# A change to a kernel

A Trainium2 kernel in raw Bass for eight cores. Each change is traced through the code before it is run; then its result is given, and at the end why.

## The inputs

From the reference program:

~~~python
kernel_name = 'mk_xattn_ffn_d2_seqx_r8_9bd6ae'
~~~

The reference program's inputs, by name, type and shape, before any split over the cores:

~~~text
x: float32 [16, 256, 128]
ctx_1024: float32 [16, 1601, 128]
mask_BxSxS2_ik1: int32 [16, 256, 1601]
mask_BxS_ik0: int32 [16, 256]
L0_xattn_Wq: float32 [16, 128, 8]
L0_xattn_bq: float32 [16, 8]
L0_xattn_Wk: float32 [16, 128, 8]
L0_xattn_bk: float32 [16, 8]
L0_xattn_Wv: float32 [16, 128, 8]
L0_xattn_bv: float32 [16, 8]
L0_xattn_Wo: float32 [128, 128]
L0_xattn_bo: float32 [128]
L0_ffn_gate_w: float32 [128, 4]
L0_ffn_gate_b: float32 [4]
L0_ffn_dp_w1: float32 [128, 64]
L0_ffn_dp_b1: float32 [64]
L0_ffn_dp_w2: float32 [64, 1]
L0_ffn_dp_b2: float32 [1]
L0_ffn_ew1: float32 [4, 128, 256]
L0_ffn_eb1: float32 [4, 256]
L0_ffn_ew2: float32 [4, 256, 128]
L0_ffn_eb2: float32 [4, 128]
L1_xattn_Wq: float32 [128, 1024]
L1_xattn_Wkv: float32 [128, 2048]
L1_xattn_Wout: float32 [1024, 128]
L1_xattn_bout: float32 [128]
L1_ffn_Wr: float32 [128, 16]
L1_ffn_Wg: float32 [16, 128, 64]
L1_ffn_Wu: float32 [16, 128, 64]
L1_ffn_Wd: float32 [16, 64, 128]
L1_ffn_Sg: float32 [128, 128]
L1_ffn_Su: float32 [128, 128]
L1_ffn_Sd: float32 [128, 128]
~~~

## The kernel

This version passes the check below. Parts that the changes do not touch are left out, as marked.

~~~python
from contextlib import ExitStack
import numpy as np
import concourse.bass as bass
from concourse import mybir
F32 = mybir.dt.float32
F16 = mybir.dt.float16
BF16 = mybir.dt.bfloat16
I32 = mybir.dt.int32
ALU = mybir.AluOpType
ACT = mybir.ActivationFunctionType
AX = mybir.AxisListType
P = 128
BANK = 512
# ... lines 14 to 19 left out
V_EARLY = 4
# ... lines 21 to 28 left out
class Jobs:
    def __init__(self, order, banks):
        self.banks = banks
        self.place = {job: n for n, (job, _) in enumerate(order)}
        self.who = [who for _, who in order]
        assert len(self.place) == len(order)
    def bank(self, job):
        return self.place[job] % self.banks
    def filled(self, job):
        return self.place[job] + 1
    def emptied(self, job):
        n = self.place[job]
        return self.who[n], self.who[:n + 1].count(self.who[n])
    def free(self, job):
        n = self.place[job] - self.banks
# ... lines 44 to 48 left out
def bring_table(nc, sh, function):
    n = sh.tables_brought
    nc.scalar.activation(sh.unused[:, n:n + 1], sh.ident[:, 0:1], function)
# ... lines 52 to 54 left out
def keep_warm(nc, bank, rows, columns, n):
    for _ in range(n):
        nc.tensor.matmul(bank, rows, columns, start=True, stop=True)
class Layernorm:
    def __init__(self, nc, ctx, sh, tag, split, turned=None, xn=None, x16=None):
        self.nc, self.sh, self.split, self.x16, self.whole = nc, sh, split, x16, x16 is None
# ... lines 61 to 78 left out
        nc, sh = self.nc, self.sh
# ... lines 80 to 90 left out
        nc, sh = self.nc, self.sh
# ... lines 92 to 98 left out
    def tensor(self, pe):
        for t in range(self.sh.TT):
            pe.wait_ge(self.s_xn, t + 1)
            mm = self.nc.tensor.transpose(self.turned[:, t * P:(t + 1) * P], self.xn[:, t, :],
                                          self.sh.ident[:, :])
# ... lines 104 to 108 left out
    def scalar_out(self, act):
        if self.split:
            act.wait_ge(self.s_turned, 1)
            self.nc.scalar.activation(self.x16[0][:, :], self.turned, ACT.Copy).then_inc(self.s_hi, 1)
def cross_attention_0(nc, sh, a, B, SQ):
    ctx_in, mask_in = a["ctx_1024"], a["mask_BxSxS2_ik1"]
    Wq, bq, Wk, bk, Wv, bv, Wo, bo = (a["L0_xattn_" + n] for n in ("Wq", "bq", "Wk", "bk", "Wv", "bv", "Wo", "bo"))
    SK = ctx_in.shape[1]
    H, D, DK = Wq.shape
    G, HG, CP = 4, 4, 4
    KT = tiles(SK)
    NT = len(KT)
    CH = tiles(SK, BANK)
    NC = len(CH)
# ... lines 123 to 126 left out
    assert HG * CP * DK == P and H == G * HG and H * DK == P and QT == 2 and B == 2
    INNER = a["L1_xattn_Wq"].shape[1]
    TB = BANK // P
    SLOTS, SCORES, LAG, PV_LAG, AHEAD = 5, 5, 2, 4, 2
    VALUES_FROM, VALUES_EVERY = NT, 3
# ... lines 132 to 144 stand in the diff
    for c in range(NC):
        place(("ctxT", 1, c), 0, NT - 1 + 2 * c)
        place(("k", 1, c), 0, 2 * NT - 5 + 2 * c)
    place(("wo",), 0, U - 5)
    for g in range(G):
        place(("q", 1, g), 0, 3 * NT - 4 + 3 * g) if g < G - 1 else place(("q", 1, g), 1, 2)
    for c in range(NC):
        place(("mask", 1, c), 0, 3 * NT + 4 * c + 7) if c < 2 else place(("mask", 1, c), 1, 4 * c - 5)
        place(("v", 1, c), 0, 3 * NT + 4 * c + 8) if c < 1 else place(("v", 1, c), 1, 4 * c - 4)
    place(("y", 0), 1, PV_LAG + 2)
    for t in range(NT):
# ... lines 156 to 162 stand in the diff
        return j in lead_in or j[:2] == ("k", 0)
    hi_by = {"act": [j for j in order if j[0] in "qk" and early(j)],
             "dve": [j for j in order if j[0] in "qk" and not early(j)]}
    FILL_PIECES = 4
    pool_fills = [(0, c, i) for c in range(2, NC) for i in range(FILL_PIECES)]
    dve_fills = [(0, 0), (0, 1)] + [(1, c) for c in range(NC)]
    pool_fill_at = {n: x for n, x in enumerate(pool_fills)}
    dve_fill_at = {NT + 17 + 2 * c: (1, c) for c in range(NC)}
# ... lines 171 to 173 left out
    with ExitStack() as ctx:
# ... lines 175 to 178 left out
        def sem(name):
            return ctx.enter_context(nc.semaphore("a0_" + name))
# ... lines 181 to 195 left out
        ctx_rows = sb("ctx_rows", [P, NT, D])
        ctxT = [sb(f"ctxT{b}", [D, SK]) for b in range(B)]
# ... lines 198 to 214 left out
        mask1_i = sb("mask1_i", [P, TT], I32)
        w_e1_in = sb("w_e1_in", list(sh.w_e1[0].shape))
        E0 = sh.b2_rows.shape[1]
        b2_in = sb("b2_in", [1, E0, D])
        b2_low = [sb(f"b2_low{i}", [1, E0, D], BF16) for i in range(2)]
# ... lines 220 to 226 stand in the diff
        bank = [ps(f"bank{i}", [P, BANK]) for i in range(2)]
        ln = Layernorm(nc, ctx, sh, "ln0", split=False, turned=score[SCORES - 1][:, :, :].rearrange("p h q -> p (h q)"),
                       xn=e[0][:, 0:TT * P // SQ, :].rearrange("p h (t d) -> p (h t) d", d=P))
        s_x = sem("x_in")
        s_w_in = [sem(f"weights_in_{i}") for i in range(3)]
# ... lines 232 to 250 left out
        s_wq_rows = sem("wq_rows_written")
        s_b_rows = sem("bias_rows_written")
        s_zero = sem("vn_zeroed")
        s_wide = sem("wo_wide_steps")
        s_id = sem("ident_steps")
# ... lines 256 to 265 stand in the diff
        s_qop = sem("q_op_rows_written")
        s_score = sem("scores_ready")
        s_max = sem("neg_max_ready")
        s_exp = sem("exp_done")
        s_rec = sem("recip_ready")
        s_vn = sem("vn_ready")
# ... lines 272 to 277 left out
        def wait_emptied(eng, job):
            who, count = jobs.emptied(job)
            eng.wait_ge(s_emptied[who], count)
        def wait_filled_in(eng, b, c):
            if (b, c) in dve_fills:
                eng.wait_ge(s_fill["dve"], dve_fills.index((b, c)) + 1)
            else:
                eng.wait_ge(s_fill["pool"], [x[:2] for x in pool_fills].count((b, c)) + [x[:2] for x in pool_fills].index((b, c)))
        def wait_mask(eng, b, c):
            if b == c == 0:
                eng.wait_ge(s_mask0_copied, 1)
# ... lines 289 to 296 stand in the diff
            who = "act" if job in hi_by["act"] else "dve"
            eng.wait_ge(s_hi[who], hi_by[who].index(job) + 1)
        late = []
        def all_partitions(x, n):
            return x.rearrange("(o n) -> o n", o=1).to_broadcast([P, n])
# ... lines 302 to 317 left out
        def _(sp):
            WHOLE = SK // P
            def load_ctx(b):
                sp.dma_start(ctx_rows[:, 0:TB, :], ctx_in[b, 0:BANK, :].rearrange("(t p) d -> p t d", p=P)).then_inc(s_ctx_head, 16)
            def load_ctx_rest(b):
                sp.dma_start(ctx_rows[:, TB:WHOLE, :],
                             ctx_in[b, BANK:WHOLE * P, :].rearrange("(t p) d -> p t d", p=P)).then_inc(s_ctx, 16)
                if SK % P:
                    sp.dma_start(ctx_rows[0:SK % P, WHOLE, :], ctx_in[b, WHOLE * P:SK, :]).then_inc(s_ctx, 16)
            def load_mask(b, part, s):
                m = mask_in[b].rearrange("(t p) s -> p t s", p=P)
                sp.dma_start(mask_i[:, :, part], m[:, :, part]).then_inc(s, 16)
            def place_k(b, g, s0, r, s, copies=range(CP)):
                if b:
                    sp.wait_ge(s_score, 2 * NT * ((b - 1) * G + g + 1))
                for c in copies:
                    sp.dma_start(k_op[g][W * c:W * c + W, s0:s0 + r],
                                 k_parts[c % 2][W * g:W * g + W, s0:s0 + r]).then_inc(s, 16)
            def load_w(i, w):
                sp.dma_start(w_stage[i], w.rearrange("h d k -> h (d k)")).then_inc(s_w_in[i], 16)
            sp.dma_start(sh.resid[:, :, :], a["x"].rearrange("b (q p) d -> p (b q) d", p=P)).then_inc(s_x, 16)
# ... lines 339 to 342 left out
            sp.dma_start(bq_in[:, :], bq.rearrange("(g h) k -> g (h k)", g=G)).then_inc(s_b, 16)
            sp.dma_start(bk_in[:, :], bk.rearrange("(o h) k -> o (h k)", o=1)).then_inc(s_b, 16)
            load_mask(0, slice(0, BANK), s_mask_head)
            load_ctx_rest(0)
            load_mask(0, slice(BANK, 2 * BANK), s_mask_second)
            sp.dma_start(bv_all[:, :], bv.rearrange("(o h) k -> o (h k)", o=1).to_broadcast([P, P])).then_inc(s_bv, 16)
            load_mask(0, slice(2 * BANK, SK), s_mask)
            for n, chunks in enumerate(K0_PLACED):
                last = ("k", 0, chunks[-1])
                s0, r = CH[chunks[0]][0], sum(CH[c][1] for c in chunks)
                wait_hi(sp, last)
                place_k(0, 0, s0, r, s_k0[n], (0, 2))
# ... lines 355 to 361 stand in the diff
            for g in range(1, G):
                place_k(0, g, 0, SK, s_k[g])
            sp.dma_start(wo_in[:, :], Wo).then_inc(s_wo, 16)
            sp.dma_start(bo_all[:, :], all_partitions(bo, P)).then_inc(s_wo, 16)
            for c in range(NC):
                wait_filled_in(sp, 0, c)
            load_mask(1, slice(0, BANK), s_mask_head)
            load_mask(1, slice(BANK, SK), s_mask)
            with nc.allow_non_contiguous_dma(reason="narrow weights, once"):
                for dst, src in late:
                    sp.dma_start(dst, src).then_inc(s_late, 16)
            wait_emptied(sp, ("k", 1, NC - 1))
            for g in range(1, G):
                sp.wait_ge(s_k[g], 16 * CP)
            for g in range(G):
                place_k(1, g, 0, SK, s_k[g])
            sp.wait_ge(s_prep, sh.B2_PREPARED)
            for i in range(2):
                sp.dma_start(sh.b2_rows[i + 1:i + 2, :, :], b2_low[i][:, :, :]).then_inc(s_b2, 16)
            sp.wait_ge(s_b2, 32)
            sp.wait_ge(s_wo, 32)
            sp.wait_ge(s_late, 16 * len(late))
        @block.gpsimd
        def _(pool):
            nc.gpsimd.memset(sh.ident[:, :], 0.0).then_inc(s_id, 1)
            pool.wait_ge(s_id, 1)
            nc.gpsimd.affine_select(out=sh.ident[:, :], in_=sh.ident[:, :], compare_op=ALU.not_equal, fill=1.0,
                                    base=0, pattern=[[-1, P]], channel_multiplier=1).then_inc(s_id, 1)
            pool.wait_ge(s_id, 2)
            nc.gpsimd.tensor_scalar(sh.ident_bf[:, :], sh.ident[:, :], 1.0, 1.0, ALU.mult, ALU.mult).then_inc(s_id, 1)
            def fill_piece(b, c, i):
                s0, r = CH[c]
# ... lines 394 to 406 left out
            def place_q(job):
                _, b, g = job
                wait_emptied(pool, job)
# ... lines 410 to 414 left out
            def scaled_v(n):
                b, u = divmod(n, U)
                g, t = divmod(u, NT)
                r, slot = KT[t][1], n % SLOTS
# ... lines 419 to 459 left out
            def split_ctx(b, c):
                w = slice(CH[c][0], CH[c][0] + CH[c][1])
                return halves([x[:, w] for x in sh.ctx16[b]], ctxT[b][:, w])
            def split_w1(pair, src, k):
                w = slice(k * BANK, (k + 1) * BANK)
# ... lines 465 to 481 left out
            for c in range(NC):
                preparations += split_ctx(0, c)
            preparations += [*b2_parts(), mask_1, ones] + [before(i) for i in range(E0)]
            for c in range(NC):
# ... lines 486 to 488 left out
            for pair, src, scale in ((sh.wk1, wkv1_in[:, 0:INNER], True), (sh.wv1, wkv1_in[:, INNER:], False),
# ... lines 490 to 492 left out
                for k in range(pair is sh.wv1, INNER // BANK):
                    preparations += split_w1(pair, src, k)
            assert len(preparations) <= U
            assert VALUES_FROM > values_ready(NC - 1)
# ... lines 497 to 504 left out
            for n in range(UNITS):
# ... lines 506 to 509 left out
                for job in at[n + 1] if n + 1 < UNITS else []:
                    if job[0] == "q":
                        place_q(job)
                if n == NT:
                    widen_wo()
                if n == U:
                    pool.wait_ge(s_late, 16 * len(late))
                    wait_emptied(pool, ("ctxT", B - 1, NC - 1))
# ... lines 518 to 520 left out
        def _(pe):
            def project(b, groups):
                out = bank[jobs.bank(("y", b))]
# ... lines 524 to 530 left out
            def job(j, groups_done=0):
                if jobs.free(j):
                    who, count = jobs.free(j)
                    pe.wait_ge(s_emptied[who], count)
                bk_ = bank[jobs.bank(j)]
                if j[0] == "ctxT":
                    _, b, c = j
                    pe.wait_ge(*((s_ctx, 16 * CTX_DMAS * (b + 1)) if c else (s_ctx_head, 16 * (b + 1))))
                    for t in range(4 * c, min(4 * c + 4, NT)):
                        r = KT[t][1]
                        mm = nc.tensor.transpose(bk_[:, (t % 4) * P:(t % 4) * P + r], ctx_rows[0:r, t, :],
                                                 sh.ident[0:r, 0:r])
                elif j[0] == "mask":
# ... lines 544 to 546 left out
                    for t in range(4 * c, min(4 * c + 4, NT)):
                        s0, r = KT[t]
# ... lines 549 to 551 left out
                elif j[0] == "q":
# ... lines 553 to 557 left out
                elif j[0] == "kd":
                    _, b, c = j
                    s0, r = CH[c]
                    wait_ctxT(pe, b, c)
                    pe.wait_ge(s_wk_first, 1)
                    mm = nc.tensor.matmul(bk_[:, 0:r], wk_rows[:, :, :].rearrange("d c w -> d (c w)"),
                                          ctxT[b][:, s0:s0 + r], start=True, stop=True)
                elif j[0] == "k":
                    _, b, c = j
                    s0, r = CH[c]
                    wait_ctxT(pe, b, c)
                    pe.wait_ge(s_w[1], 1)
                    mm = nc.tensor.matmul(bk_[:, 0:r], w_in[:, 1, :, :].rearrange("d h k -> d (h k)"),
                                          ctxT[b][:, s0:s0 + r], start=True, stop=True)
                elif j[0] == "v":
# ... lines 573 to 575 left out
                    for t in range(4 * c, min(4 * c + 4, NT)):
                        s0, r = KT[t]
                        mm = nc.tensor.matmul(bk_[0:r, (t % 4) * P:(t % 4 + 1) * P], ctxT[b][:, s0:s0 + r],
                                              w_in[:, 2, :, :].rearrange("p h k -> p (h k)"), start=True, stop=True)
                elif j[0] == "v1":
                    s0, r = KT[j[1]]
                    pe.wait_ge(s_prep, values_ready(j[1] // 4))
                    for i, (x, y) in enumerate(PASSES):
                        mm = nc.tensor.matmul(bk_[0:r, :], sh.ctx16[0][x][:, s0:s0 + r], sh.wv1[y][:, 0:BANK],
                                              start=(i == 0), stop=(i == 2))
                elif j[0] == "wo":
                    pe.wait_ge(s_wide, 1 + G)
                    for g in range(G):
                        mm = nc.tensor.transpose(bk_[:, g * P:(g + 1) * P],
                                                 wo_wide[:, g, :, :].rearrange("p h k -> p (h k)"), sh.ident[:, :])
                elif j[0] == "y":
# ... lines 592 to 594 left out
                mm.then_inc(s_filled, 1)
            def scores(n):
                b, u = divmod(n, U)
                g, t = divmod(u, NT)
                s0, r = KT[t]
                if t == 0:
                    pe.wait_ge(s_qop, HG * (q_jobs.index(("q", b, g)) + 1))
                if b == g == 0 and t in [4 * c for c in K0_DIRECT]:
                    pe.wait_ge(s_kd, t // 4 + 1)
                    wait_emptied(pe, ("kd", 0, t // 4))
                elif b == g == 0 and t in [4 * chunks[0] for chunks in K0_PLACED]:
                    pe.wait_ge(s_k0[[4 * chunks[0] for chunks in K0_PLACED].index(t)], 16 * CP)
                elif t == 0:
# ... lines 608 to 610 left out
                for half in range(2):
# ... lines 612 to 614 left out
                    o = score[w % SCORES][0:r, :, :]
# ... lines 616 to 620 left out
            def pv(n):
                b, u = divmod(n, U)
                g, t = divmod(u, NT)
                r = KT[t][1]
# ... lines 625 to 633 left out
            def turn_w(i):
                pe.wait_ge(s_w_in[i], 16)
                rows = w_stage[i].rearrange("h (d k) -> h k d", k=DK)
                for k in range(DK):
                    mm = nc.tensor.transpose(w_turned[i][:, k * H:(k + 1) * H], rows[:, k, :], sh.ident[0:H, 0:H])
                mm.then_inc(s_w_turned[i], 1)
            def turn_biases():
                pe.wait_ge(s_b_rows, 2)
                nc.tensor.transpose(bias_turned[:, 0:G], bq_rows[:, :, :].rearrange("g c w -> g (c w)"), sh.ident[0:G, 0:G])
                nc.tensor.transpose(bias_turned[:, G:G + 1], bk_rows[:, :, :].rearrange("g c w -> g (c w)"),
                                    sh.ident[0:1, 0:1])
                nc.tensor.transpose(bias_turned[:, G + 1:G + 2], bk_in[:, :], sh.ident[0:1, 0:1]).then_inc(s_b_turned, 1)
            def warm(n):
                keep_warm(nc, attn_acc[:, 1, 0:P], sh.ident_bf[:, :], sh.ident_bf[:, :], n)
            turn_w(1)
            turn_w(0)
            warm(4)
            job(lead_in[0])
# ... lines 652 to 658 stand in the diff
                for q in range(QT):
                    mm = nc.tensor.transpose(mask_turned[:, t * SQ + q * P:t * SQ + (q + 1) * P],
# ... lines 661 to 679 stand in the diff
                for j in at[n]:
                    job(j)
                if n >= PV_LAG:
                    pv(n - PV_LAG)
            for n in range(UNITS - PV_LAG, UNITS):
                pv(n)
                if n == UNITS - PV_LAG:
                    who, count = jobs.free(("y", B - 1))
                    pe.wait_ge(s_emptied[who], count)
                    wait_emptied(pe, ("wo",))
                    project(B - 1, range(G - 1))
            keep_warm(nc, score[0][:, 0, 0:P], sh.ident_bf[:, :], sh.ident_bf[:, :], 10)
            job(("y", B - 1), groups_done=G - 1)
            keep_warm(nc, score[0][:, 0, 0:P], sh.ident_bf[:, :], sh.ident_bf[:, :], 16)
        def bias_of(j):
            return (bq_cols[:, j[2]:j[2] + 1], SQ) if j[0] == "q" else (bk_col, CH[j[2]][1])
        def high_part(j):
            return q_mix[:, :] if j[0] == "q" else k_parts[0][:, CH[j[2]][0]:CH[j[2]][0] + CH[j[2]][1]]
        def target_free(eng, j):
            if j[0] == "q" and q_jobs.index(j):
                eng.wait_ge(s_qop, HG * q_jobs.index(j))
            if j[0] == "k" and j[1]:
                for s in s_k0 + s_k[1:]:
                    eng.wait_ge(s, 16 * CP)
        @block.scalar
        def _(act):
# ... lines 706 to 708 left out
            def repeat_group0(dst, i, scale, s):
                act.wait_ge(s_w_turned[i], 1)
                src = w_turned[i].rearrange("d (k h) -> d h k", k=DK)[:, 0:HG, :]
                nc.scalar.activation(dst.rearrange("d c (h k) -> d c h k", h=HG),
                                     src.unsqueeze(1).to_broadcast([D, CP, HG, DK]), ACT.Copy, scale=scale).then_inc(s, 1)
            def place_w(i):
                act.wait_ge(s_w_turned[i], 1)
                nc.scalar.activation(w_in[:, i, :, :], w_turned[i].rearrange("d (k h) -> d h k", k=DK),
                                     ACT.Copy).then_inc(s_w[i], 1)
            def empty(j):
                if j[0] == "kd":
                    s0, r = CH[j[2]]
                    act.wait_ge(s_filled, jobs.filled(j))
                    act.wait_ge(s_b_cols, 1)
                    nc.scalar.activation(k_op[0][:, s0:s0 + r], bank[jobs.bank(j)][:, 0:r], ACT.Identity,
                                         bias=bk_rep).then_inc(s_kd_hi, 1)
                elif j in hi_by["act"]:
                    act.wait_ge(s_filled, jobs.filled(j))
                    act.wait_ge(s_b_cols, 1)
                    target_free(act, j)
# ... lines 729 to 754 stand in the diff
                if n >= SLOTS:
                    act.wait_ge(s_pv, n - SLOTS + 1)
                for i in range(HG):
                    w = 2 * n + i // 2
                    if i % 2 == 0:
                        act.wait_ge(s_max, w + 1)
                    ex = nc.scalar.activation(e[n % SLOTS][0:r, i, :], score[w % SCORES][0:r, i % 2, :], ACT.Exp,
# ... lines 762 to 766 left out
        @block.vector
        def _(dve):
            dve.wait_ge(s_x, 16)
            for t in range(TT):
                nc.vector.bn_stats(sh.stats[:, t, :], sh.resid[:, t, :]).then_inc(s_stats, 1)
# ... lines 772 to 779 stand in the diff
                    s0, r = CH[j[2]]
                    ins = nc.vector.tensor_copy(ctxT[j[1]][:, s0:s0 + r], bk_[:, 0:r])
                elif j[0] == "mask":
                    _, b, c = j
                    turned = bk_[:, :].bitcast(BF16)
                    lo, hi_ = 4 * c, min(4 * c + 4, NT)
                    r = KT[hi_ - 1][1]
# ... lines 787 to 790 left out
                elif j[0] == "v":
                    _, b, c = j
                    lo, hi_ = 4 * c, min(4 * c + 4, NT)
                    r = KT[hi_ - 1][1]
# ... lines 795 to 799 left out
                elif j[0] == "kd":
                    s0, r = CH[j[2]]
# ... lines 802 to 809 left out
                elif j[0] in "qk":
# ... lines 811 to 819 left out
                    if j[0] == "k":
                        s0, r = CH[j[2]]
# ... lines 822 to 824 left out
                elif j[0] == "v1":
                    r = KT[j[1]][1]
                    ins = nc.vector.tensor_copy(sh.v[0][0:r, j[1], :], bk_[0:r, :])
                elif j[0] == "wo":
                    ins = nc.vector.tensor_copy(wo_T[:, :, :], bk_[:, :].rearrange("p (g d) -> p g d", g=G))
                elif j[0] == "y":
                    ins = nc.vector.tensor_tensor(yb[:, :, :], bk_[:, 0:QT * P].rearrange("p (q d) -> p q d", q=QT),
                                                  bo_all[:, :].unsqueeze(1).to_broadcast([P, QT, P]), ALU.add)
                ins.then_inc(s_emptied[jobs.emptied(j)[0]], 1)
# ... lines 834 to 843 left out
            def fill_chunk(b, c):
                s0, r = CH[c]
                dve.wait_ge(*((s_mask_second, 16) if (b, c) == (0, 1) else
                              (s_mask, 16 * (b + 1)) if c else (s_mask_head, 16 * (b + 1))))
                if b and c == 0:
                    dve.wait_ge(s_filled, jobs.filled(("mask", b - 1, NC - 1)))
                nc.vector.tensor_scalar(fill[:, :, s0:s0 + r], mask_i[:, :, s0:s0 + r], 0.0, MASK_FILL,
                                        ALU.is_equal, ALU.mult).then_inc(s_fill["dve"], 1)
            def maximum(n):
                r = KT[n % U % NT][1]
                for w in (2 * n, 2 * n + 1):
                    dve.wait_ge(s_score, w + 1)
                    nc.vector.tensor_reduce(neg_max[n % SLOTS][0:r, w % 2 * 2:w % 2 * 2 + 2],
                                            score[w % SCORES][0:r, :, :], AX.X, ALU.max,
                                            negate=True).then_inc(s_max, 1)
            def reciprocal(n):
                r, slot = KT[n % U % NT][1], n % SLOTS
# ... lines 861 to 864 left out
            def copy_attn(bg):
                b, g = divmod(bg, G)
                dve.wait_ge(s_pv, (bg + 1) * NT)
                if b:
                    dve.wait_ge(s_filled, jobs.filled(("y", b - 1)))
                nc.vector.tensor_copy(attn[:, g, :], attn_acc[:, g % 2, :]).then_inc(s_att, 1)
            dve.wait_ge(s_id, 2)
            nc.vector.tensor_reduce(head_rows[:, :], sh.ident[:, :].rearrange("p (c h k) -> p h c k", c=CP, h=HG),
                                    AX.XY, ALU.add).then_inc(s_const, 1)
            empty(lead_in[0])
            dve.wait_ge(s_b_turned, 1)
            nc.vector.tensor_copy(bias_cols[:, :], bias_turned).then_inc(s_b_cols, 1)
            ln.vector_out(dve)
            fill_chunk(0, 0)
# ... lines 879 to 885 stand in the diff
                if n >= NT and n % NT == PV_LAG:
                    copy_attn(n // NT - 1)
                if n >= AHEAD:
                    maximum(n)
                if n in dve_fill_at:
                    fill_chunk(*dve_fill_at[n])
                for j in at[n - 1] if n else []:
                    empty(j)
# ... lines 894 to 898 left out
            empty(("y", B - 1))
            dve.wait_ge(s_y, B * (1 + QT))
def moe_ffn_0(nc, sh):
    TT, DH = sh.TT, sh.DH
    D, E, HE = sh.w_e1[0].shape
    HC = HE // P
    N = E * HC
    CH = tiles(sh.ctx16[0][0].shape[1], BANK)
    NC = len(CH)
    assert HC == 2 and TT * P == BANK and TT * (DH + E) <= BANK
    HBANKS, YBANKS, VBANKS = 3, 2, 2
    with ExitStack() as ctx:
        def sb(name, shape, dt=F32):
            return ctx.enter_context(nc.sbuf_tensor("f0_" + name, shape, dt))
        def ps(name):
            return ctx.enter_context(nc.psum_tensor("f0_" + name, [P, BANK], F32))
        def sem(name):
            return ctx.enter_context(nc.semaphore("f0_" + name))
# ... lines 917 to 927 left out
        hid = [sb(f"hid{i}", [P, BANK]) for i in range(N)]
# ... lines 929 to 932 left out
        early = [("k", c) for c in range(NC)] + [("v", t) for t in range(V_EARLY)]
        ebank = [*vbank, *ybank, rbank, *hbank]
        obank = [*vbank, *ybank]
        assert len(early) == len(ebank) and len(obank) == E == NC
# ... lines 937 to 953 left out
        def _(sp):
            pass
        @block.tensor
        def _(pe):
            def project(m):
                if m > NC:
# ... lines 960 to 963 left out
                for i, (x, y) in enumerate(PASSES):
                    if kind == "k":
                        s0, r = CH[n]
                        mm = nc.tensor.matmul(out[:, 0:r], sh.wk1[x][:, 0:P], sh.ctx16[0][y][:, s0:s0 + r],
                                              start=(i == 0), stop=(i == 2))
                    else:
                        mm = nc.tensor.matmul(out[:, :], sh.ctx16[0][x][:, n * P:(n + 1) * P], sh.wv1[y][:, BANK:2 * BANK],
# ... lines 971 to 1004 left out
            for m in range(NC):
                project(m)
            ln.tensor(pe)
            project(NC)
# ... lines 1009 to 1017 left out
            for m in range(NC + 1, len(early)):
                project(m)
        @block.scalar
        def _(act):
            def copy_early(m):
                kind, n = early[m]
                act.wait_ge(s_vfilled, m + 1)
                if kind == "k":
                    s0, r = CH[n]
                    nc.scalar.activation(sh.k[0][0][:, s0:s0 + r], ebank[m][:, 0:r], ACT.Copy,
                                         scale=1.0 / W_SCALE).then_inc(s_khi, 1)
                else:
                    nc.scalar.activation(sh.v[1][:, n, :], ebank[m][:, :], ACT.Copy).then_inc(s_v, 1)
# ... lines 1031 to 1037 left out
            copy_early(NC)
# ... lines 1039 to 1054 left out
            for m in range(NC + 1, len(early)):
                copy_early(m)
        @block.vector
        def _(dve):
            tt, ts, stt = nc.vector.tensor_tensor, nc.vector.tensor_scalar, nc.vector.scalar_tensor_tensor
            def k_low(n):
                s0, r = CH[n]
# ... lines 1062 to 1144 left out
def cross_attention_1(nc, sh, a, B, SQ):
    D, INNER = sh.wq1[0].shape
# ... lines 1147 to 1150 left out
    SK = sh.ctx16[0][0].shape[1]
    KT = tiles(SK)
    NT = len(KT)
    CH = tiles(SK, BANK)
    NC = len(CH)
# ... lines 1156 to 1159 left out
    SLOTS, BANKS, QPAIRS = 4, 4, 4
    TB = BANK // P
    assert 2 * DH == P and B == 2 and QT == 2 and INNER == 2 * BANK and NC == 4 and HP == 8 and K_RING == 4
# ... lines 1163 to 1171 left out
    for n in range(1, PAIRS1):
        b, p = divmod(n, HP)
        extra[max(0, QT * n - 3)].append(("q", b, p))
        for c in range(NC):
            extra[0 if n == 1 else QT * n - 3 + c // 2].append(("k", b, p, c))
    extra[U + 1].append(("y", 0))
    def step(s):
        first, second = ([("t", s - 1, i, c) for c in range(NC)] if 1 <= s <= UNITS else [] for i in range(2))
# ... lines 1180 to 1187 left out
    lead_in = [("v", 0, 1, V_EARLY + n) for n in range(4)] + [("q", 0, 0), ("v", 0, 1, V_EARLY + 4)]
    order = lead_in + [j for todo in steps for j in todo if j[0] in ("t", "v", "k", "q", "pv", "y")]
    def emptier(j):
        if j[0] == "t":
            return "dve" if j[2:] in ((0, 3), (1, 0), (1, 2)) else "act"
        return "act" if j[0] in ("k", "pv") or j in lead_in[:2] else "dve"
    jobs = Jobs([(j, emptier(j)) for j in order], BANKS)
    q_jobs, k_jobs = ([j for j in order if j[0] == kind] for kind in "qk")
    with ExitStack() as ctx:
# ... lines 1197 to 1200 left out
        def sem(name):
            return ctx.enter_context(nc.semaphore("a1_" + name))
        qT = [sb(f"qT{i}", [P, QPAIRS, SQ], F16) for i in range(2)]
        kT, v = sh.k, sh.v
        k_in = [sb(f"k_in{i}", [P, BANK]) for i in range(2)]
# ... lines 1206 to 1214 left out
        gu_pieces = [(i, k, min(TB, PAIRS + 1 - k)) for i in range(2) for k in range(0, PAIRS + 1, TB)]
        w_gu_in = [x[:, 0:2 * BANK].bitcast(F32).rearrange("d (n f) -> d n f", f=P) for x in sh.ctx_space[0]]
        CTX_USED = max(jobs.filled(v_left[-1]), jobs.filled(("k", 0, HP - 1, NC - 1)))
        score = ps("score", [P, NC * BANK])
        bank = [ps(f"bank{i}", [P, BANK]) for i in range(BANKS)]
        x16 = [sh.xnT[:, :].bitcast(F16)[:, i * B * SQ:(i + 1) * B * SQ] for i in range(2)]
        ln = Layernorm(nc, ctx, sh, "ln2", split=True, x16=x16, turned=score[:, 0:BANK],
                       xn=outT[:, 0:TT * P // SQ, :].rearrange("p h q -> p (h q)").rearrange("p (t d) -> p t d", t=TT))
        s_filled = sem("bank_filled")
        s_emptied = {who: sem("bank_emptied_by_" + who) for who in ("act", "dve")}
# ... lines 1225 to 1243 left out
        def taken(i, half):
            return score[:, 2 * BANK * i:2 * BANK * i + (SK - 2 * BANK if half else 2 * BANK)]
        def wait_emptied(eng, job):
            who, count = jobs.emptied(job)
            eng.wait_ge(s_emptied[who], count)
# ... lines 1249 to 1252 left out
        def _(sp):
            with nc.allow_non_contiguous_dma(reason="narrow weights, once"):
                for dst, src in late:
                    sp.dma_start(dst, src).then_inc(s_late, 16)
                sp.wait_ge(s_filled, CTX_USED)
                for m, (i, k, n) in enumerate(gu_pieces):
                    if m >= 2:
                        sp.wait_ge(s_split, m - 1)
                    src = a["L1_ffn_" + ("Sg", "Su")[i]]
                    if k < PAIRS:
                        src = a["L1_ffn_" + ("Wg", "Wu")[i]][2 * k:2 * (k + n)].rearrange("e d f -> d e f")
                        sp.dma_start(w_gu_in[m % 2].rearrange("d n (i f) -> d (n i) f", f=F), src).then_inc(s_gu_in[m % 2], 16)
                    else:
                        sp.dma_start(w_gu_in[m % 2][:, 0, :], src).then_inc(s_gu_in[m % 2], 16)
            sp.wait_ge(s_late, 16 * len(late))
        @block.tensor
        def _(pe):
# ... lines 1270 to 1277 left out
            def job(j):
                if jobs.free(j):
                    who, count = jobs.free(j)
                    pe.wait_ge(s_emptied[who], count)
                bk_ = bank[jobs.bank(j)]
# ... lines 1283 to 1287 left out
                elif j[0] == "k":
                    _, b, p, c = j
                    s0, r = CH[c]
# ... lines 1291 to 1293 left out
                elif j[0] == "v":
                    _, b, half, t = j
                    s0, r = KT[t]
                    w = slice(half * BANK, (half + 1) * BANK)
# ... lines 1298 to 1300 left out
                elif j[0] == "t":
                    _, d, i, c = j
                    pe.wait_ge(s_norm, 2 * d + i + 1)
                    for t in range(4 * c, min(4 * c + 4, NT)):
                        s0, r = KT[t]
                        mm = nc.tensor.transpose(bk_[0:r, (t % 4) * P:(t % 4 + 1) * P],
                                                 e[(2 * d + i) % SLOTS][:, s0:s0 + r], sh.ident[:, :])
                elif j[0] == "pv":
                    _, d = j
                    b, p, q = unit(d)
                    wait_emptied(pe, ("t", d, 1, NC - 2))
                    wait_emptied(pe, ("t", d, 1, NC - 1))
# ... lines 1313 to 1323 left out
                mm.then_inc(s_filled, 1)
# ... lines 1325 to 1369 left out
        def _(act):
            ln.scalar(act)
            ln.scalar_out(act)
            def q_high(j):
                _, b, p = j
                n = b * HP + p
                act.wait_ge(s_filled, jobs.filled(j))
# ... lines 1377 to 1380 left out
            def copy_k(j):
                m, r = k_jobs.index(j), CH[j[3]][1]
                act.wait_ge(s_filled, jobs.filled(j))
                if m >= 2:
                    act.wait_ge(s_k, m - 1)
                nc.scalar.activation(k_in[m % 2][:, 0:r], bank[jobs.bank(j)][:, 0:r], ACT.Copy,
                                     scale=1.0 / W_SCALE).then_inc(s_emptied["act"], 1)
            def copy_turned(j):
                act.wait_ge(s_filled, jobs.filled(j))
                if j[1] >= 2:
                    act.wait_ge(s_filled, jobs.filled(("pv", j[1] - 2)))
                dst, src = turned(j)
                nc.scalar.activation(dst, src, ACT.Copy).then_inc(s_emptied["act"], 1)
# ... lines 1394 to 1399 left out
            def copy_out(d):
                b, p, q = unit(d)
                act.wait_ge(s_filled, jobs.filled(("pv", d)))
                if b:
                    act.wait_ge(s_filled, jobs.filled(("y", b - 1)))
                nc.scalar.activation(outT[:, p, q * P:(q + 1) * P], bank[jobs.bank(("pv", d))][:, 0:P],
                                     ACT.Copy).then_inc(s_emptied["act"], 1)
            for j in lead_in:
                if j[0] == "q":
                    q_high(j)
                elif emptier(j) == "act":
                    act.wait_ge(s_filled, jobs.filled(j))
                    nc.scalar.activation(v[j[2]][:, j[3], :], bank[jobs.bank(j)][:, :],
                                         ACT.Copy).then_inc(s_emptied["act"], 1)
# ... lines 1414 to 1428 left out
        def _(pool):
# ... lines 1430 to 1469 left out
            nc.gpsimd.tensor_scalar(sh.ident16[:, :], sh.ident[:, :], 1.0, 1.0, ALU.mult, ALU.mult).then_inc(s_prep, 1)
# ... lines 1471 to 1482 left out
        def _(dve):
            def empty(j):
                dve.wait_ge(s_filled, jobs.filled(j))
                bk_ = bank[jobs.bank(j)]
                if j[0] == "y":
                    add_to_resid(j[1], bk_)
                elif j[0] == "q":
                    n = j[1] * HP + j[2]
                    dve.wait_ge(s_qhi, n + 1)
                    hi, lo = (x[:, n % QPAIRS, :] for x in qT)
                    nc.vector.scalar_tensor_tensor(out=lo, in0=bk_[:, 0:SQ], scalar=-1.0 / W_SCALE, in1=hi,
                                                   op0=ALU.mult, op1=ALU.subtract).then_inc(s_emptied["dve"], 1)
                elif j[0] == "v":
                    _, b, half, t = j
                    if b:
                        dve.wait_ge(s_filled, jobs.filled(("pv", U // 2 * (half + 1) - 1)))
                    r = KT[t][1]
                    nc.vector.tensor_copy(v[half][0:r, t, :], bk_[0:r, :]).then_inc(s_emptied["dve"], 1)
                else:
                    if j[1] >= 2:
                        dve.wait_ge(s_filled, jobs.filled(("pv", j[1] - 2)))
                    dst, src = turned(j)
                    nc.vector.tensor_copy(dst, src).then_inc(s_emptied["dve"], 1)
            def add_to_resid(b, projected):
                nc.vector.tensor_tensor(yb[:, :, :], projected[:, 0:QT * D].rearrange("p (q d) -> p q d", q=QT),
                                        sh.b_out1[:, :].unsqueeze(1).to_broadcast([P, QT, D]),
                                        ALU.add).then_inc(s_emptied["dve"], 1)
                by_dve = [j for j in order if emptier(j) == "dve"]
                dve.wait_ge(s_emptied["dve"], jobs.emptied(("y", b))[1] if b < B - 1 else len(by_dve) + 1)
# ... lines 1512 to 1516 left out
            def take(d, i, half):
# ... lines 1518 to 1521 left out
                if half == 0 and d >= 2:
                    dve.wait_ge(s_filled, jobs.filled(("t", d - 2, i, NC - 1)))
# ... lines 1524 to 1555 left out
def moe_ffn_1(nc, sh, out):
    TT, E, F = sh.TT, sh.order.shape[1], sh.F
    D = sh.w_gu[0].shape[0]
# ... lines 1559 to 1564 left out
    with ExitStack() as ctx:
# ... lines 1566 to 1569 left out
        def sem(name):
            return ctx.enter_context(nc.semaphore("f1_" + name))
# ... lines 1572 to 1621 left out
        def _(sp):
            tiles_out = out.rearrange("b (q p) d -> p (b q) d", p=P)
            for h in range(2):
                sp.wait_ge(s_total, h + 1)
                sp.dma_start(tiles_out[:, h * HALF:(h + 1) * HALF, :],
                             total[:, h * HALF:(h + 1) * HALF, :]).then_inc(s_stored, 16)
            sp.wait_ge(s_stored, 32)
# ... lines 1629 to 1692 left out
        def _(act):
# ... lines 1694 to 1702 left out
            def high(n):
# ... lines 1704 to 1706 left out
                nc.scalar.activation(hid[n % HIDS][0][:, :], gated[n % WIDE][:, :], ACT.Copy).then_inc(s_hi, 1)
# ... lines 1708 to 1792 left out
def program(nc, a, out):
    B, SQ, D = a["x"].shape
    SK = a["ctx_1024"].shape[1]
# ... lines 1796 to 1803 left out
        sh = Shared()
        sh.TT, sh.DH, sh.F, sh.PAIRS, sh.DIM_HEAD = TT, DH, F, E1 * F // P, 64
        sh.resid = sb("resid", [P, TT, D])
        sh.xnT = sb("xnT", [D, B * SQ])
        sh.stats = sb("stats", [P, TT, 6])
        sh.ident = sb("ident", [P, P])
        sh.unused, sh.tables_brought = sb("unused", [P, 16]), 0
        sh.ident_bf = sb("ident_bf", [P, P], BF16)
        sh.ctx_space = [[sb(f"ctx16_{b}_{i}", [D, SK + SK % 2], F16) for i in range(2)] for b in range(B)]
        sh.ctx16 = [[x[:, 0:SK] for x in pair] for pair in sh.ctx_space]
        sh.wq1, sh.wk1, sh.wv1 = ([sb(f"{x}_{i}", [D, INNER], F16) for i in range(2)] for x in ("wq1", "wk1", "wv1"))
        sh.w_out1 = sb("w_out1", [P, INNER // P, D])
        sh.b_out1 = sb("b_out1", [P, D])
        sh.mask_fill = sb("mask_fill", [P, TT])
        sh.v = [ctx.enter_context(nc.sbuf_tensor("v0", [P, -(-SK // P), INNER // 2], F32, side="right"))]
# ... lines 1819 to 1837 left out
        sh.w_gu = [sb(f"w_gu{i}", [D, 2, sh.PAIRS + 1, P], F16) for i in range(2)]
        sh.w_d = sb("w_d", [P, sh.PAIRS + 1, D])
        sh.w_router1 = sb("w_router1", [D, E1])
        sh.select = sb("select", [P, TT, E1, F], F16)
        sh.order = sb("order", [P, E1])
        sh.ident16 = sb("ident16", [P, P], F16)
# ... lines 1844 to 1862 left out
~~~

## The check

Each version is built for the chip and then run in the instruction-level simulator with its race detector on. The run must end, and the outputs must be finite and agree with the reference within bounds. A version can fail by a data race, a semaphore race, a deadlock, NaN or inf, wrong values, a read of memory that it has not written, or a refusal by the build. The simulator fills memory that was never written with NaN and refuses most reads of bytes that still belong to an earlier tile.

## Change 1, to the kernel above

~~~diff
--- before.py
+++ after.py
@@ -132,13 +132,13 @@
     W = HG * DK
     K0_DIRECT = (0,)
     K0_PLACED = tuple((c,) for c in range(len(K0_DIRECT), NC))
-    lead_in = [("ctxT", 0, 0), ("kd", 0, 0), ("q", 0, 0), ("k", 0, 1)]
+    lead_in = [("ctxT", 0, 0), ("kd", 0, 0), ("q", 0, 0)]
     at = {u: [] for u in range(UNITS)}
     def place(job, b, u):
         at[b * U + u].append(job)
-    for u, job in ((0, ("mask", 0, 1)), (1, ("v", 0, 0)), (2, ("ctxT", 0, 2)), (3, ("k", 0, 2)), (4, ("v", 0, 1)),
-                   (5, ("ctxT", 0, 3)), (6, ("mask", 0, 2)), (7, ("k", 0, 3)), (8, ("k", 0, 0)), (8, ("q", 0, 1)),
-                   (9, ("v", 0, 2)), (10, ("mask", 0, 3)), (11, ("v", 0, 3))):
+    for u, job in ((0, ("k", 0, 1)), (1, ("mask", 0, 1)), (1, ("v", 0, 0)), (3, ("k", 0, 2)), (4, ("v", 0, 1)),
+                   (5, ("mask", 0, 2)), (6, ("k", 0, 0)), (7, ("k", 0, 3)), (7, ("q", 0, 1)), (8, ("v", 0, 2)),
+                   (9, ("mask", 0, 3)), (10, ("v", 0, 3))):
         place(job, 0, u)
     for g in range(2, G):
         place(("q", 0, g), 0, NT * g - 6)
@@ -156,7 +156,7 @@
         place(("v1", t), 1, VALUES_FROM + VALUES_EVERY * t)
     order = lead_in + [j for u in range(UNITS) for j in at[u]] + [("y", B - 1)]
     def emptier(j):
-        return "act" if j[:2] == ("ctxT", 0) and j[2] > 1 else "kd" if j[0] == "kd" else "dve"
+        return "kd" if j[0] == "kd" else "dve"
     jobs = Jobs([(j, emptier(j)) for j in order], 2)
     q_jobs = [j for j in order if j[0] == "q"]
     def early(j):
@@ -220,7 +220,7 @@
         score = [ps(f"score{i}", [P, HG // 2, SQ]) for i in range(SCORES)]
         w_stage = [x[0:H, :, :].rearrange("h a b -> h (a b)") for x in e[2:5]]
         mask_turned = score[SCORES - 1][:, :, :].rearrange("p h q -> p (h q)").bitcast(BF16)
-        ctx1_turned = score[2][:, :, :].rearrange("p h q -> p (h q)")
+        ctx_turned = [None] + [x[:, :, :].rearrange("p h q -> p (h q)") for x in score[0:NC - 1]]
         bias_turned = score[3][:, :, :].rearrange("p h q -> p (h q)")[:, 0:G + 2]
         attn_acc = ps("attn_acc", [P, 2, SQ])
         w_turned = [x[:, :, :].rearrange("p h q -> p (h q)")[:, 0:P] for x in (*score[0:2], attn_acc)]
@@ -256,10 +256,10 @@
         s_fill = {"dve": sem("fill_chunks_by_dve"), "pool": sem("fill_pieces_by_pool")}
         s_mask0 = sem("first_mask_chunk_turned")
         s_mask0_copied = sem("first_mask_chunk_copied")
-        s_ctx1 = sem("second_ctx_chunk_turned")
-        s_ctx1_copied = sem("second_ctx_chunk_copied")
+        s_ctx_turned = sem("first_ctx_rest_turned")
+        s_ctx_copied = sem("first_ctx_rest_copied")
         s_filled = sem("bank_filled")
-        s_emptied = {"dve": sem("bank_emptied_dve"), "act": sem("bank_emptied_act"), "kd": sem("k_direct_lo_ready")}
+        s_emptied = {"dve": sem("bank_emptied_dve"), "kd": sem("k_direct_lo_ready")}
         s_hi = {"act": sem("hi_part_ready_act"), "dve": sem("hi_part_ready_dve")}
         s_k0 = [sem(f"k_placed_group0_{n}") for n in range(len(K0_PLACED))]
         s_k = [sem(f"k_placed_group{g}") for g in range(G)]
@@ -289,8 +289,8 @@
             else:
                 wait_emptied(eng, ("mask", b, c))
         def wait_ctxT(eng, b, c):
-            if (b, c) == (0, 1):
-                eng.wait_ge(s_ctx1_copied, 1)
+            if b == 0 and c:
+                eng.wait_ge(s_ctx_copied, c)
             else:
                 wait_emptied(eng, ("ctxT", b, c))
         def wait_hi(eng, job):
@@ -355,7 +355,7 @@
                 wait_emptied(sp, last)
                 place_k(0, 0, s0, r, s_k0[n], (1, 3))
                 if n == len(K0_PLACED) - 2:
-                    sp.wait_ge(s_filled, jobs.filled(("ctxT", 0, NC - 1)))
+                    sp.wait_ge(s_ctx_turned, NC - 1)
                     load_ctx(1)
                     load_ctx_rest(1)
             wait_emptied(sp, ("k", 0, 0))
@@ -652,7 +652,7 @@
             turn_biases()
             warm(6)
             ln.tensor(pe)
-            for j in lead_in[1:-1]:
+            for j in lead_in[1:]:
                 job(j)
             wait_filled_in(pe, 0, 0)
             for t in range(TB):
@@ -661,19 +661,19 @@
                                              fill[:, q, t * P:(t + 1) * P], sh.ident_bf[:, :])
             mm.then_inc(s_mask0, 1)
             pe.wait_ge(s_ctx, 16 * CTX_DMAS)
-            for t in range(TB, 2 * TB):
-                mm = nc.tensor.transpose(ctx1_turned[:, (t - TB) * P:(t - TB + 1) * P], ctx_rows[:, t, :], sh.ident[:, :])
-            mm.then_inc(s_ctx1, 1)
-            warm(14)
-            job(lead_in[-1])
-            warm(4)
             for i in range(2):
                 pe.wait_ge(s_w[i], 1)
+            for c in range(1, NC):
+                for t in range(TB * c, min(TB * c + TB, NT)):
+                    r = KT[t][1]
+                    mm = nc.tensor.transpose(ctx_turned[c][:, t % TB * P:t % TB * P + r], ctx_rows[0:r, t, :],
+                                             sh.ident[0:r, 0:r])
+                mm.then_inc(s_ctx_turned, 1)
+            turn_w(2)
             pe.wait_ge(s_b_cols, 1)
-            wait_ctxT(pe, 0, 1)
+            wait_ctxT(pe, 0, NC - 1)
             for n in range(AHEAD):
                 scores(n)
-            turn_w(2)
             for n in range(UNITS):
                 if n >= AHEAD:
                     scores(n)
@@ -729,26 +729,21 @@
                     bias, N = bias_of(j)
                     nc.scalar.activation(high_part(j), bank[jobs.bank(j)][:, 0:N], ACT.Identity,
                                          bias=bias).then_inc(s_hi["act"], 1)
-                elif jobs.emptied(j)[0] == "act":
-                    s0, r = CH[j[2]]
-                    act.wait_ge(s_filled, jobs.filled(j))
-                    nc.scalar.activation(ctxT[j[1]][:, s0:s0 + r], bank[jobs.bank(j)][:, 0:r],
-                                         ACT.Copy).then_inc(s_emptied["act"], 1)
             repeat_group0(wk_rows[:, :, :], 1, 1.0, s_wk_first)
             repeat_group0(wq_rows[:, 0, :, :], 0, 0.125, s_wq_first)
             place_w(1)
             place_w(0)
-            for j in lead_in[:-1]:
+            for j in lead_in:
                 empty(j)
             act.wait_ge(s_mask0, 1)
             nc.scalar.activation(fillT[:, 0:TB, :], mask_turned.rearrange("p (t q) -> p t q", q=SQ),
                                  ACT.Copy).then_inc(s_mask0_copied, 1)
-            act.wait_ge(s_ctx1, 1)
-            nc.scalar.activation(ctxT[0][:, BANK:2 * BANK], ctx1_turned, ACT.Copy).then_inc(s_ctx1_copied, 1)
-            empty(lead_in[-1])
+            for c in range(1, NC):
+                s0, r = CH[c]
+                act.wait_ge(s_ctx_turned, c)
+                nc.scalar.activation(ctxT[0][:, s0:s0 + r], ctx_turned[c][:, 0:r], ACT.Copy).then_inc(s_ctx_copied, 1)
+            place_w(2)
             for n in range(UNITS):
-                if n == 1:
-                    place_w(2)
                 for j in at[n - 1] if n else []:
                     empty(j)
                 r = KT[n % U % NT][1]
@@ -772,8 +767,6 @@
             dve.wait_ge(s_stats, TT)
             ln.vector(dve)
             def empty(j):
-                if jobs.emptied(j)[0] == "act":
-                    return
                 bk_ = bank[jobs.bank(j)]
                 dve.wait_ge(s_filled, jobs.filled(j))
                 if j[0] == "ctxT":
@@ -879,7 +872,6 @@
             for j in (("q", 0, 0), ("kd", 0, 0)):
                 empty(j)
             fill_chunk(0, 1)
-            empty(("k", 0, 1))
             for n in range(AHEAD):
                 maximum(n)
             for n in range(UNITS):
~~~

### Trace

1. Hunks in order.
- Job lists: ("k",0,1) leaves `lead_in` for `at[0]`. ("ctxT",0,2) and ("ctxT",0,3) stop being jobs. The mask, k and q jobs move about one unit earlier, and ("k",0,0) now precedes ("k",0,3).
- `emptier`: the "act" owner goes away.
- PSUM: `ctx1_turned` (score[2]) becomes `ctx_turned` = [None, score[0], score[1], score[2]].
- Semaphores: `s_ctx_turned` and `s_ctx_copied` replace the ctx1 pair, and `s_emptied["act"]` is dropped.
- `wait_ctxT`: for b == 0 and c > 0 it waits `s_ctx_copied` >= c.
- SP: the guard of `load_ctx(1)` becomes `s_ctx_turned` >= NC-1.
- PE: `lead_in[1:]`; the `s_w` waits move up; three chunks are turned; `turn_w(2)` precedes the scores; two warms go.
- ACT: three copies, `place_w(2)` before the unit loop, the ctxT branch removed.
- DVE: the early return and the explicit `empty(("k",0,1))` go.

2. Does `ctx_turned` overwrite live PSUM? A score tile is 2 x 256 fp32 = 2 KiB, one bank (QT = 2). `w_turned` uses score[0], score[1] and attn_acc; bias is in score[3]; layernorm and `mask_turned` are in score[4]. PE now runs `pe.wait_ge(s_w[i], 1)` for i = 0, 1 before the first ctx transpose. On ACT, both `repeat_group0` calls precede `place_w(1)` and `place_w(0)`; the Trainium skill's PSUM page calls ScalarE's queue strict FIFO. So every read of `w_turned[0]` and `w_turned[1]` precedes those increments. score[2] has no other printed early user.

3. Could PE and ACT meet in one bank? For c = 1, PE writes score[0] and increments to 1; ACT then reads score[0] while PE writes score[1]. For c = 3, PE writes score[2] and goes on to attn_acc. PE returns to score[0] only in `scores(0)`, after `wait_ctxT(pe, 0, NC - 1)`, which is `s_ctx_copied` >= 3. All three copies are finished. scores(0) and scores(1) take w = 0..3, score[0..3]; score[3] is covered by the `s_b_cols` wait. Mask in score[4] is copied on ACT ahead of the ctx copies. The banks stay apart.

4. Are shapes right? NC is 4 (asserted in cross_attention_1). Chunk c takes tiles 4c up to min(4c+4, NT), at column `t % TB * P` = (t % 4) * 128. A last tile of r rows reads `ctx_rows[0:r, t, :]` with `ident[0:r, 0:r]` and writes r columns. The copy reads 0:CH[c][1], exactly the sum of those widths. No unwritten columns are read. PE waits all of `s_ctx` (16 * CTX_DMAS) first.

5. Is `ctx_rows` free when batch 1 is loaded? K0_PLACED is ((1,),(2,),(3,)), so at n = 1 SP waits `s_ctx_turned` >= 3. That increment sits on the last transpose of chunk 3. The TensorE page says matmuls complete in program order, and chunk 0's transposes came earlier. The overwrite is ordered. Only PE increments this semaphore, so values 1, 2, 3 are unambiguous; the same holds for ACT's `s_ctx_copied`.

6. Does moving `turn_w(2)` and `place_w(2)` create a cycle or an attn_acc conflict? PE waits `s_w_in[2]`. The printed SP queue holds no load_w call from `bq_in` on, so that load would lie in the hidden lines just before, ahead of SP's printed waits. ACT waits `s_w_turned[2]` after its ctx copies, and PE does not wait for the copies until after `turn_w(2)`; no cycle. The printed `warm` calls into attn_acc all precede `turn_w(2)`. The next writer is pv(0) at PE n = 4, which needs values from v(0,0). The v job's waits are hidden, but its matmul reads `w_in[:, 2]`, and the diff moves the write of those bytes earlier.

7. Do the emptied counts still match execution order? The new order is 0 ctxT0, 1 kd, 2 q00, 3 k01, 4 mask1, 5 v0, 6 k2, 7 v1, 8 mask2, 9 k00, 10 k3, 11 q01, 12 v2, 13 mask3, 14 v3. DVE empties q00 before kd, but kd counts on its own semaphore. k01 is emptied at DVE n = 1 from `at[0]`. `hi_by["act"]` is q00, k01, k2, k00, k3, since `early` still takes every ("k", 0); ACT visits them in that order. "kd" is not a substring of "qk", so it stays out. The DVE early return was for "act" jobs, none of which remain.

8. Can the bank ring block? At PE n = 1, v0 (place 5) needs k01 emptied. DVE n = 1 needs ACT's high part at ACT n = 1, which needs only exp(0) and the fill at PE n = 0. At PE n = 8, v2 (12) needs k3 (10): DVE n = 8 first takes `maximum(8)`, whose scores PE issued before its n = 8 jobs. It closes.

9. Are the earlier masks too early for the Pool fills? mask2 at PE n = 5 needs four pieces, Pool units 0 to 3. If a piece follows `scaled_v(3)`, that needs reciprocal(3), which LAG = 2 suggests is DVE n = 5; the calling lines are left out. DVE n = 5 needs scores(5), issued before that job, and v1 from PE n = 4. mask3 at PE n = 9 needs Pool unit 7. Pool unit 6 now runs `place_q` for q01 (`at[7]`), waiting for DVE n = 8. DVE n = 8 needs scores(8) and jobs of PE n = 7. Unit 7 needs reciprocal(7) near DVE n = 9, after scores(9), again ahead of mask3 on PE. `scaled_v(7)` reuses a slot freed by pv(2) at PE n = 6. No cycle appears.

10. Do consumers get their operands? scores(4) waits `s_k0[0]` >= 64 from k01, filled at PE n = 0; scores(8) uses k2 from n = 3; scores(12) uses k3 from n = 7. Masks 1, 2, 3 are emptied at DVE n = 2, 6, 10, before units 4, 8, 12. v chunks at 1, 4, 8, 10 are emptied at DVE 2, 5, 9, 11; pv of their first units comes at PE 4, 8, 12, 16.

11. Does swapping k00 and k3 break SP's placement of groups 1 to 3? Waiting only for k00 no longer implies k3, but SP's loop has already done `wait_emptied(sp, last)` with last = ("k", 0, 3), then waits for ("k", 0, 0). Both parts of all chunks are present.

12. Who reads `ctxT[0]` without `wait_ctxT`? Pool's `split_ctx(0, c)`; its direct waits are left out. If a piece follows `scaled_v(0)`, the chain runs `s_ctx_copied` >= 3, scores(0), exp(0), reciprocal, Pool, so data is older than before. The printed Pool wait names ("ctxT", B-1, NC-1), still a job.

13. Nothing found fails. The riskiest new access is scores(0) and scores(1) writing score[0..2] after ACT reads the turned context; `wait_ctxT(pe, 0, NC - 1)` closes it. The remaining doubt is the hidden Pool and DVE loop lines behind the earlier masks. The forecast is a pass.

Verdict before the run: it passes the check (chance of passing: 86 in 100).

### Result

The version passed the check. It also gave the right result on a Trainium2 chip.

## Why change 1 passed

A near version failed with a data race:

~~~text
PsumBankConflict: PSUM bank conflict (core 0): PE WRITE(a0_score0) and the earlier Activation READ(a0_score0) both use PSUM bank 0, partitions 0-31, and nothing orders them: the earlier instruction is Activation instruction #7 and engine PE is only synchronized with Activation instructions through #5.
Prior Instruction I-2254 : ACT Activation wait:S[a0_weights_turned_0]>=1 out=[dt.float32@a0_w_in_set:[[384, 128], [1, 128]]] in=[dt.float32@a0_score0_set:[[512, 128], [1, 16], [16, 8]], 0, 1, 0] func=ActivationFunctionType.Copy  update:S[a0_weights_placed_0]++1
[cut]
~~~

From that version to this one:

~~~diff
--- before.py
+++ after.py
@@ -662,4 +662,6 @@
             mm.then_inc(s_mask0, 1)
             pe.wait_ge(s_ctx, 16 * CTX_DMAS)
+            for i in range(2):
+                pe.wait_ge(s_w[i], 1)
             for c in range(1, NC):
                 for t in range(TB * c, min(TB * c + TB, NT)):
@@ -669,6 +671,4 @@
                 mm.then_inc(s_ctx_turned, 1)
             turn_w(2)
-            for i in range(2):
-                pe.wait_ge(s_w[i], 1)
             pe.wait_ge(s_b_cols, 1)
             wait_ctxT(pe, 0, NC - 1)
~~~

The riskiest access is the new transpose of context chunk 1 into `score[0]`. `ctx_turned` now takes `score[0:NC - 1]`, while `w_turned` still has its first two members in `score[0]` and `score[1]`. Activation reads those in `repeat_group0` and then in `place_w(1)` and `place_w(0)`.

The line that keeps this right is `pe.wait_ge(s_w[i], 1)` for both i, now ahead of the transpose loop. `place_w` raises `s_w[i]` on the reading instruction itself, and the Trainium skill's PSUM page says engine-attached updates fire on completion.

The near version waited on `s_w` only after `turn_w(2)`. Its message names the pair: Activation I-2254, reading `a0_score0` and updating `a0_weights_placed_0`, which is `place_w(0)`, against a PE write of the same bank. PE was synchronized through Activation #5, while the read is #7. `place_w(1)` on `score[1]` is likely the same fault for chunk 2, but no report of it is shown.

The rule comes from the message, and the PSUM page agrees: two engines on one bank and quadrant must be ordered. In the kernel before the change the turned chunk lay in `score[2]`, and the `s_w` waits stood before `scores(0)`, the next printed write to `score[0]`.

The trace in hindsight. The forecast was right. Step 2 decided it: it tied the `s_w` waits to the last reads of `w_turned[0]` and `w_turned[1]`, which is what the near version lacked.

Step 1 is false where it says "The mask, k and q jobs move about one unit earlier": ("mask",0,1) goes from 0 to 1, ("k",0,1) from the lead-in to 0, ("k",0,2) stays at 3, ("k",0,3) at 7, and ("k",0,0) moves two, 8 to 6. Step 7 lists the true order.

Step 13 ranked the later `scores` writes riskiest, not the transposes. Steps 6, 9 and 12 leaned on left-out lines; the pass settles their doubts (cycles in 6 and 9, the order of a read in 12) for the simulator, and the chip run gave the right result.

To carry over. When a PSUM tile gets an extra early use as scratch, list every earlier reader or writer of that bank on another engine, and check that the new first write is ordered after the last of them on each such engine, as here by a wait on the last reader's own semaphore.
